# A change to a kernel

A Trainium2 kernel in Tile. Each change is traced through the code before it is run; then its result is given, and at the end why.

## The inputs

From the reference program:

~~~python
kernel_name = 'mk_macaron_d1_jaxref_r8_c379bd'
_drawn_inputs = setup_inputs
def setup_inputs(seed: int=0):
    np.random.seed(seed)
    _w = jnp.asarray
    def _L0_attn_setup():
        import jax, jax.numpy as jnp
        import numpy as np
        import math
        DIM = 128
        NUM_HEADS = 16
        HEAD_DIM = DIM // NUM_HEADS
        MAX_BIAS = 8.0
        SCALE = HEAD_DIM ** (-0.5)
        def _alibi_slopes(n):
            def pow2(n):
                start = 2.0 ** (-2.0 ** (-(math.log2(n) - 3)))
                return [start * start ** i for i in range(n)]
            if math.log2(n).is_integer():
                return pow2(n)
            c = 2 ** math.floor(math.log2(n))
            return pow2(c) + _alibi_slopes(2 * c)[0::2][:n - c]
        def _rotate_half(t):
            t1, t2 = jnp.split(t, 2, axis=-1)
            return jnp.concatenate([-t2, t1], axis=-1)
        key = jax.random.key(seed)
        k1, k2, k3, k4 = jax.random.split(key, 4)
        B, N, C = (2, 256, DIM)
        x = jax.random.normal(k1, (B, N, C), dtype=jnp.float32)
        qkv_w = jax.random.normal(k2, (3 * C, C), dtype=jnp.float32) * C ** (-0.5)
        proj_w = jax.random.normal(k3, (C, C), dtype=jnp.float32) * C ** (-0.5)
        proj_b = jax.random.normal(k4, (C,), dtype=jnp.float32) * 0.01
        slopes = jnp.asarray(np.array(_alibi_slopes(NUM_HEADS), dtype=np.float32))
        return {'x': x, 'qkv_w': qkv_w, 'proj_w': proj_w, 'proj_b': proj_b, 'slopes': slopes}
    _L0_attn_in = _L0_attn_setup()
    def _L0_ffn_setup():
        import jax, jax.numpy as jnp
        import numpy as np
        D = 128
        F = 352
        E = 8
        TOP_K = 2
        key = jax.random.key(seed)
        ks = jax.random.split(key, 6)
        std = 0.02
        x = jax.random.normal(ks[0], (2, 256, D), dtype=jnp.float32)
        router_w = jax.random.normal(ks[1], (D, E), dtype=jnp.float32) * std
        w1 = jax.random.normal(ks[2], (E, D, F), dtype=jnp.float32) * std
        v1 = jax.random.normal(ks[3], (E, D, F), dtype=jnp.float32) * std
        w2 = jax.random.normal(ks[4], (E, F, D), dtype=jnp.float32) * std
        bias = jnp.zeros((D,), dtype=jnp.float32)
        return {'x': x, 'router_w': router_w, 'w1': w1, 'v1': v1, 'w2': w2, 'bias': bias}
    _L0_ffn_in = _L0_ffn_setup()
    _d = {'L0_attn_x': _L0_attn_in['x'], 'L0_attn_qkv_w': _L0_attn_in['qkv_w'], 'L0_attn_proj_w': _L0_attn_in['proj_w'], 'L0_attn_proj_b': _L0_attn_in['proj_b'], 'L0_attn_slopes': _L0_attn_in['slopes'], 'L0_ffn_router_w': _L0_ffn_in['router_w'], 'L0_ffn_w1': _L0_ffn_in['w1'], 'L0_ffn_v1': _L0_ffn_in['v1'], 'L0_ffn_w2': _L0_ffn_in['w2'], 'L0_ffn_bias': _L0_ffn_in['bias']}
    _x0 = _d['L0_attn_x']
    _d['L0_attn_x'] = jax.random.normal(jax.random.fold_in(jax.random.key(seed), 1), (8, 256, 128), dtype=_x0.dtype)
    del _x0
    return _d
def setup_inputs(seed=0):
    import zlib
    import numpy as np
    out = dict(_drawn_inputs(seed))
    spreads = {'L0_ffn_bias': (0.0, 0.1)}
    factors = {'L0_attn_proj_b': 5.756,
     'L0_ffn_router_w': 8.0,
     'L0_ffn_w1': 8.0,
     'L0_ffn_v1': 8.0,
     'L0_ffn_w2': 8.0}
    for name, (base, spread) in spreads.items():
        noise = np.random.default_rng([zlib.crc32(name.encode()), seed]).standard_normal(out[name].shape)
        drawn = base * np.exp(spread * noise) if base else spread * noise
        out[name] = jnp.asarray(drawn.astype(out[name].dtype))
    for name, factor in factors.items():
        out[name] = (out[name] * factor).astype(out[name].dtype)
    return out
~~~

## The kernel

This version passes the check below.

~~~python
from contextlib import ExitStack
import concourse.bass as bass
import concourse.tile as tile
from concourse import mybir
from concourse.masks import make_identity
from concourse._compat import with_exitstack
F32 = mybir.dt.float32
I32 = mybir.dt.int32
AF = mybir.ActivationFunctionType
ALU = mybir.AluOpType
AX = mybir.AxisListType
P = 128
D = 128
E = 8
F = 352
NB, SEQ = 8, 256
NBLK = 4
TT = 4
TB = TT * P
H, HD = 16, 8
LN_EPS = 1e-5
C2 = 118
WW = 2 * F + 3 * D
REG = NB * SEQ + P
NT = (2 * NB * SEQ + E * (P - 1)) // P
SPARE = NT - 2 * NB * SEQ // P
ROWS = E * REG + SPARE * P
HOP = 5
@with_exitstack
def tile_macaron(
    ctx: ExitStack,
    tc: tile.TileContext,
    x: bass.AP,
    qkv_wT: bass.AP,
    proj_wT: bass.AP,
    proj_b: bass.AP,
    slopes: bass.AP,
    router_w: bass.AP,
    w1: bass.AP,
    v1: bass.AP,
    w2: bass.AP,
    bias: bass.AP,
    rope: bass.AP,
    out: bass.AP,
):
    nc = tc.nc
    xf = x.rearrange("b (n p) d -> p (b n) d", p=P)
    of = out.rearrange("b (n p) d -> p (b n) d", p=P)
    const = ctx.enter_context(tc.tile_pool(name="const", bufs=1))
    res = ctx.enter_context(tc.tile_pool(name="res", bufs=1))
    work = ctx.enter_context(tc.tile_pool(name="work", bufs=2))
    PS = bass.MemoryType.PSUM
    ps_a = ctx.enter_context(tc.tile_pool(name="ps_a", bufs=4, space=PS))
    ps_b = ctx.enter_context(tc.tile_pool(name="ps_b", bufs=2, space=PS))
    ps_c = ctx.enter_context(tc.tile_pool(name="ps_c", bufs=2, space=PS))
    dram = ctx.enter_context(tc.tile_pool(name="dram", bufs=1, space=bass.MemoryType.DRAM))
    xs0 = []
    for b in range(NBLK):
        t = res.tile([P, TT, D], F32, tag=f"x0_{b}", name=f"x0_{b}")
        nc.sync.dma_start(t, xf[:, b * TT : (b + 1) * TT, :])
        xs0.append(t)
    rw = const.tile([P, E], F32, name="rw")
    nc.scalar.dma_start(rw, router_w)
    wall = const.tile([P, E, WW], F32, name="wall")
    hb = const.tile([P, D], F32, name="hb")
    pb = const.tile([P, D], F32, name="pb")
    sl = const.tile([P, H], F32, name="sl")
    nc.gpsimd.memset(wall[:, :, 2 * F + 2 * D :], 0.0)
    nc.scalar.dma_start(hb, bias.partition_broadcast(P))
    for e in range(E):
        nc.sync.dma_start(wall[:, e, 0:F], w1[e])
        nc.scalar.dma_start(wall[:, e, F : 2 * F], v1[e])
    for e in range(E):
        for c in range(3):
            n = min(C2, F - C2 * c)
            nc.sync.dma_start(
                wall[:n, e, 2 * F + c * D : 2 * F + (c + 1) * D], w2[e, C2 * c : C2 * c + n, :]
            )
    qkvT = const.tile([P, 3 * D], F32, name="qkvT")
    nc.sync.dma_start(qkvT, qkv_wT)
    pwT = const.tile([P, D], F32, name="pwT")
    nc.sync.dma_start(pwT, proj_wT)
    cs = const.tile([P, 2, 2, 2, HD], F32, name="cs")
    nc.sync.dma_start(cs, rope.rearrange("(n p) a b d -> p n a b d", p=P))
    nc.sync.dma_start(pb, proj_b.partition_broadcast(P))
    nc.sync.dma_start(sl, slopes.partition_broadcast(P))
    ident = const.tile([P, P], F32, name="ident")
    make_identity(nc, ident)
    half = const.tile([P, TT], F32, name="half")
    nc.vector.memset(half, -0.5)
    tri = const.tile([P, E, E], F32, name="tri")
    nc.gpsimd.memset(tri, 1.0)
    nc.gpsimd.affine_select(
        out=tri, in_=tri, compare_op=ALU.is_gt, fill=0.0, base=0,
        pattern=[[1, E], [-1, E]], channel_multiplier=0,
    )
    before = const.tile([P, P], F32, name="before")
    nc.gpsimd.memset(before, 1.0)
    nc.gpsimd.affine_select(
        out=before, in_=before, compare_op=ALU.is_gt, fill=0.0, base=0,
        pattern=[[1, P]], channel_multiplier=-1,
    )
    ones = const.tile([P, P], F32, name="ones")
    nc.gpsimd.memset(ones, 1.0)
    def counting(shape, pattern, name):
        ci = const.tile(shape, I32, name=f"{name}_i")
        nc.gpsimd.iota(ci, pattern=pattern, base=0, channel_multiplier=0)
        cf = const.tile(shape, F32, name=name)
        nc.vector.tensor_copy(cf, ci)
        return cf
    regions = counting([P, E], [[REG, E]], "regions")
    steps128 = counting([P, E, 16], [[0, E], [P, 16]], "steps128")
    tiles = counting([P, NT, E], [[1, NT], [0, E]], "tiles")
    upto = const.tile([P, E, E], F32, name="upto")
    nc.gpsimd.memset(upto, 1.0)
    nc.gpsimd.affine_select(
        out=upto, in_=upto, compare_op=ALU.is_ge, fill=0.0, base=0,
        pattern=[[1, E], [-1, E]], channel_multiplier=0,
    )
    zeros = const.tile([P, D], F32, name="zeros")
    nc.gpsimd.memset(zeros, 0.0)
    hs = []
    for i in range(3):
        t = const.tile([P, 3 * C2], F32, tag=f"h{i}", name=f"h{i}")
        nc.gpsimd.memset(t[:, F:], 0.0)
        hs.append(t)
    mask = const.tile([P, 4], F32, name="mask")
    nc.vector.tensor_reduce(
        mask, ident.rearrange("p (i j d) -> p j i d", j=4, d=HD), AX.XY, ALU.add
    )
    vpad = []
    for i in range(3):
        t = const.tile([P, 2, H, 32], F32, tag=f"vp{i}", name=f"vp{i}")
        nc.gpsimd.memset(t, 0.0)
        nc.gpsimd.memset(t[:, :, :, HD : HD + 1], 1.0)
        vpad.append(t)
    strip = SEQ + P
    alibi = const.tile([P, H, strip], F32, name="alibi")
    def build_alibi():
        di = work.tile([P, strip], I32, tag="di", name="di", bufs=1)
        nc.gpsimd.iota(di, pattern=[[1, strip]], base=-P, channel_multiplier=-1)
        df = work.tile([P, 2 * SEQ], F32, tag="qkT", name="df")[:, :strip]
        nc.vector.tensor_copy(df, di)
        nc.vector.tensor_scalar(df, df, 0.0, None, ALU.min)
        for h in range(H):
            nc.gpsimd.tensor_scalar(
                alibi[:, h, :], df, sl[:, h : h + 1], 8.0, ALU.mult, ALU.mult
            )
            yield
    def run(*gens):
        for g in gens:
            for _ in g:
                pass
    def ln_stats(xt, tag, eng):
        st = work.tile([P, TT, 6], F32, tag="st", name=f"st_{tag}")
        mv = work.tile([P, TT, 2], F32, tag="mv", name=f"mv_{tag}", bufs=4)
        for t in range(TT):
            nc.vector.bn_stats(st[:, t, :], xt[:, t, :])
        for t in range(TT):
            nc.vector.bn_aggr(mv[:, t, :], st[:, t, :])
        rs = work.tile([P, TT], F32, tag="rs", name=f"rs_{tag}", bufs=4)
        nt = work.tile([P, 2, TT], F32, tag="nt", name=f"nt_{tag}", bufs=4)
        eng.tensor_scalar(nt[:, 0], mv[:, :, 1], LN_EPS, None, ALU.add)
        nc.gpsimd.tensor_tensor(rs, nt[:, 0], half, ALU.pow)
        eng.tensor_tensor(nt[:, 1], rs, rs, ALU.mult)
        eng.tensor_tensor(nt[:, 0], nt[:, 0], nt[:, 1], ALU.mult)
        eng.tensor_scalar(nt[:, 0], nt[:, 0], -0.5, 1.5, ALU.mult, ALU.add)
        eng.tensor_tensor(rs, rs, nt[:, 0], ALU.mult)
        return mv, rs
    def ln_apply(xt, stats, xn, xnT, tag, eng):
        mv, rs = stats
        for t in range(TT):
            eng.tensor_scalar(
                xn[:, t, :], xt[:, t, :], mv[:, t, 0:1], rs[:, t : t + 1],
                ALU.subtract, ALU.mult,
            )
        yield HOP
        pt = ps_b.tile([P, TB], F32, tag="B", name=f"lnT_{tag}")
        for t in range(TT):
            nc.tensor.transpose(pt[:, t * P : (t + 1) * P], xn[:, t, :], ident)
        nc.scalar.copy(xnT, pt)
        yield HOP
    class Part:
        def __init__(self, i):
            self.i = i
            self.xs = dram.tile([ROWS, D], F32, tag=f"xs{i}", name=f"xs{i}")
            self.ys = dram.tile([NT * P, D], F32, tag=f"ys{i}", name=f"ys{i}")
            self.pick = res.tile([P, NBLK, 2, TT, E], F32, tag="pick", name=f"pick{i}")
            self.row = res.tile([P, NBLK, 2, TT], I32, tag="row", name=f"row{i}")
            self.out_row = res.tile([P, NBLK, 2, TT], I32, tag="orow", name=f"orow{i}")
            apart(
                nc.scalar.dma_start(
                    self.xs[E * REG :, :].rearrange("(n p) d -> p n d", p=P),
                    zeros.unsqueeze(1).to_broadcast([P, SPARE, D]),
                ),
                f"xs{i}",
            )
            self.next = regions
            self.table = None
    def route(part, b, xn, xnT, io, tag, eng):
        pl = ps_c.tile([P, TT, E], F32, tag="C", name=f"rl_{tag}")
        for t in range(TT):
            nc.tensor.matmul(pl[:, t, :], xnT[:, t * P : (t + 1) * P], rw, start=True, stop=True)
        mx = work.tile([P, TT], F32, tag="r_mx", name=f"r_mx_{tag}")
        sc = work.tile([P, TT, E], F32, tag="r_sc", name=f"r_sc_{tag}")
        sm = work.tile([P, TT], F32, tag="r_sm", name=f"r_sm_{tag}")
        full = [P, TT, E]
        nc.vector.tensor_reduce(mx, pl, AX.X, ALU.max)
        nc.vector.tensor_tensor(sc, pl, mx.unsqueeze(2).to_broadcast(full), ALU.subtract)
        yield 2
        nc.scalar.activation(sc, sc, AF.Exp)
        yield 2
        nc.vector.tensor_reduce(sm, sc, AX.X, ALU.add)
        nc.vector.reciprocal(sm, sm)
        eng.tensor_tensor(sc, sc, sm.unsqueeze(2).to_broadcast(full), ALU.mult)
        quad = [P, TT, E, E]
        other = sc.unsqueeze(2).to_broadcast(quad)
        own = sc.unsqueeze(3).to_broadcast(quad)
        gt = work.tile(quad, F32, tag="r_gt", name=f"r_gt_{tag}")
        eq = work.tile(quad, F32, tag="r_eq", name=f"r_eq_{tag}")
        nc.vector.tensor_tensor(gt, other, own, ALU.is_gt)
        nc.vector.tensor_tensor(eq, other, own, ALU.is_equal)
        eng.tensor_tensor(eq, eq, tri.unsqueeze(1).to_broadcast(quad), ALU.mult)
        eng.tensor_tensor(gt, gt, eq, ALU.add)
        yield HOP
        rank = work.tile(full, F32, tag="r_rank", name=f"r_rank_{tag}")
        nc.vector.tensor_reduce(rank, gt, AX.X, ALU.add)
        both = work.tile(full, F32, tag="r_both", name=f"r_both_{tag}")
        nc.vector.tensor_scalar(both, rank, 1.5, None, ALU.is_lt)
        pick = part.pick[:, b]
        for k in range(2):
            eng.tensor_scalar(pick[:, k], rank, float(k), None, ALU.is_equal)
        yield HOP
        pp = ps_c.tile([P, 2, TT, E], F32, tag="C", name=f"rp_{tag}")
        nc.tensor.matmul(pp[:, 0], before, both, start=True, stop=True)
        nc.tensor.matmul(pp[:, 1], ones, both, start=True, stop=True)
        upon = work.tile([P, TT + 1, E], F32, tag="r_upon", name=f"r_upon_{tag}", bufs=3)
        for t in range(TT):
            nc.vector.tensor_tensor(
                upon[:, t + 1], part.next if t == 0 else upon[:, t], pp[:, 1, t], ALU.add
            )
        row = work.tile(full, F32, tag="r_row", name=f"r_row_{tag}")
        nc.vector.tensor_tensor(row[:, 0], pp[:, 0, 0], part.next, ALU.add)
        nc.vector.tensor_tensor(row[:, 1:], pp[:, 0, 1:], upon[:, 1:TT], ALU.add)
        part.next = upon[:, TT]
        prod = work.tile([P, 2, TT, E], F32, tag="r_prod", name=f"r_prod_{tag}")
        pair = [P, 2, TT, E]
        eng.tensor_tensor(prod, pick, row.unsqueeze(1).to_broadcast(pair), ALU.mult)
        yield HOP
        with nc.allow_low_precision("whole numbers below 2**24"):
            nc.vector.tensor_reduce(part.row[:, b], prod, AX.X, ALU.add)
        for k in range(2):
            for t in range(TT):
                ins = nc.gpsimd.indirect_dma_start(
                    out=part.xs, in_=xn[:, t, :], in_offset=None,
                    out_offset=bass.IndirectOffsetOnAxis(ap=part.row[:, b, k, t : t + 1], axis=0),
                )
                apart(ins, f"xs{part.i}")
        prod = work.tile([P, 2, TT, E], F32, tag="r_prod", name=f"r_prodw_{tag}")
        eng.tensor_tensor(prod, pick, sc.unsqueeze(1).to_broadcast(pair), ALU.mult)
        yield HOP
        nc.vector.tensor_reduce(io["wt"], prod, AX.X, ALU.add)
        yield 1
    def apart(ins, group):
        tc.declare_no_dep(ins.ins, group=group, reason="rows of their own")
        tc.add_to_no_dep_group(group, ins.ins)
    def ffn_in(i, b):
        return dict(
            wt=res.tile([P, 2, TT], F32, tag=f"wt_{b}", name=f"wt{i}_{b}"),
            xb=res.tile([P, TT, D], F32, tag=f"xb_{b}", name=f"xb{i}_{b}"),
        )
    def ffn_prep(part, b, xt, stats, io, eng):
        i = part.i
        nc.gpsimd.tensor_tensor(
            io["xb"], xt, hb.unsqueeze(1).to_broadcast([P, TT, D]), ALU.add
        )
        xn = res.tile([P, TT, D], F32, tag=f"xn_{b}", name=f"xn{i}_{b}")
        xnT = work.tile([P, TB], F32, tag="xnT", name=f"xnT{i}_{b}")
        yield from ln_apply(xt, stats, xn, xnT, f"f{i}_{b}", eng)
        yield from route(part, b, xn, xnT, io, f"f{i}_{b}", eng)
    def make_table(part):
        i = part.i
        free = work.tile([P, E], I32, tag="t_free", name=f"t_free{i}")
        nc.vector.tensor_copy(free, part.next)
        for e in range(E):
            r = nc.sync.value_load(free[0:1, e : e + 1], min_val=0, max_val=E * REG - P)
            apart(nc.sync.dma_start(part.xs[bass.ds(r, P), :], zeros), f"xs{i}")
        cnt = work.tile([P, E], F32, tag="t_cnt", name=f"t_cnt{i}")
        nc.vector.tensor_tensor(cnt, part.next, regions, ALU.subtract)
        more = work.tile([P, E, 16], F32, tag="t_more", name=f"t_more{i}", bufs=1)
        nc.vector.tensor_tensor(
            more, cnt.unsqueeze(2).to_broadcast([P, E, 16]), steps128, ALU.is_gt
        )
        nt = work.tile([P, E], F32, tag="t_nt", name=f"t_nt{i}")
        nc.vector.tensor_reduce(nt, more, AX.X, ALU.add)
        acc = work.tile([P, E, E], F32, tag="t_acc", name=f"t_acc{i}", bufs=1)
        nc.vector.tensor_tensor(
            acc, upto, nt.unsqueeze(1).to_broadcast([P, E, E]), ALU.mult
        )
        end = work.tile([P, E], F32, tag="t_end", name=f"t_end{i}")
        nc.vector.tensor_reduce(end, acc, AX.X, ALU.add)
        past = work.tile([P, NT, E], F32, tag="t_past", name=f"t_past{i}", bufs=1)
        wide = [P, NT, E]
        nc.vector.tensor_tensor(past, tiles, end.unsqueeze(1).to_broadcast(wide), ALU.is_ge)
        eid = work.tile([P, NT], F32, tag="t_eid", name=f"t_eid{i}")
        nc.vector.tensor_reduce(eid, past, AX.X, ALU.add)
        nc.vector.tensor_tensor(past, past, nt.unsqueeze(1).to_broadcast(wide), ALU.mult)
        first = work.tile([P, NT], F32, tag="t_first", name=f"t_first{i}")
        nc.vector.tensor_reduce(first, past, AX.X, ALU.add)
        nc.vector.tensor_tensor(first, tiles[:, :, 0], first, ALU.subtract)
        nc.vector.tensor_scalar(first, first, float(P), None, ALU.mult)
        table = work.tile([P, 2, NT], I32, tag="table", name=f"table{i}")
        nc.vector.scalar_tensor_tensor(
            table[:, 0], eid, float(REG), first, ALU.mult, ALU.add
        )
        nc.vector.tensor_scalar(table[:, 1], eid, float(E - 1), float(WW), ALU.min, ALU.mult)
        part.table = table
        move = work.tile([P, E], F32, tag="t_move", name=f"t_move{i}")
        nc.vector.tensor_tensor(move, end, nt, ALU.subtract)
        nc.vector.scalar_tensor_tensor(
            move, move, float(P), regions, ALU.mult, ALU.subtract
        )
        all_ = [P, NBLK * 2 * TT, E]
        pick = part.pick.rearrange("p b k t e -> p (b k t) e")
        nc.vector.tensor_tensor(pick, pick, move.unsqueeze(1).to_broadcast(all_), ALU.mult)
        by = work.tile([P, NBLK * 2 * TT], F32, tag="t_by", name=f"t_by{i}")
        nc.vector.tensor_reduce(by, pick, AX.X, ALU.add)
        nc.vector.tensor_tensor(
            part.out_row.rearrange("p b k t -> p (b k t)"),
            part.row.rearrange("p b k t -> p (b k t)"), by, ALU.add,
        )
    def ffn(part):
        i = part.i
        make_table(part)
        flat = wall.rearrange("p e w -> p (e w)")
        xts, hts, ws = {}, {}, {}
        def load(j):
            row = nc.sync.value_load(
                part.table[0:1, 0, j : j + 1], min_val=0, max_val=ROWS - P
            )
            xr = work.tile([P, D], F32, tag="xr", name=f"xr{i}_{j}", bufs=6)
            nc.sync.dma_start(xr, part.xs[bass.ds(row, P), :])
            return xr
        xrs = {j: load(j) for j in range(4)}
        def turn_x(j):
            pt = ps_b.tile([P, P], F32, tag="B", name=f"xT{i}_{j}")
            nc.tensor.transpose(pt, xrs.pop(j), ident)
            xts[j] = work.tile([P, P], F32, tag="xT", name=f"xTs{i}_{j}", bufs=3)
            nc.scalar.copy(xts[j], pt)
            ws[j] = nc.tensor.value_load(
                part.table[0:1, 1, j : j + 1], min_val=0, max_val=(E - 1) * WW
            )
        def hidden(j):
            xT = xts.pop(j)
            pg = ps_a.tile([P, F], F32, tag="A", name=f"g{i}_{j}")
            pv = ps_a.tile([P, F], F32, tag="A", name=f"v{i}_{j}")
            nc.tensor.matmul(pg, xT, flat[:, bass.ds(ws[j], F)], start=True, stop=True)
            nc.tensor.matmul(pv, xT, flat[:, bass.ds(ws[j] + F, F)], start=True, stop=True)
            gs = work.tile([P, F], F32, tag="wide", name=f"gs{i}_{j}", bufs=8)
            nc.scalar.activation(gs, pg, AF.Gelu)
            nc.vector.tensor_tensor(hs[j % 3][:, :F], gs, pv, ALU.mult)
        def turn_h(j):
            pt = ps_b.tile([P, 3, P], F32, tag="B", name=f"hT{i}_{j}")
            for c in range(3):
                nc.tensor.transpose(pt[:C2, c, :], hs[j % 3][:, c * C2 : (c + 1) * C2], ident)
            hts[j] = work.tile([P, 3, P], F32, tag="wide", name=f"hTs{i}_{j}", bufs=8)
            nc.vector.tensor_copy(hts[j][:C2], pt[:C2])
        def second(j):
            py = ps_c.tile([P, D], F32, tag="C", name=f"y{i}_{j}")
            for c in range(3):
                nc.tensor.matmul(
                    py, hts[j][:C2, c, :], flat[:C2, bass.ds(ws[j] + 2 * F + c * D, D)],
                    start=(c == 0), stop=(c == 2),
                )
            yo = work.tile([P, D], F32, tag="yo", name=f"yo{i}_{j}", bufs=4)
            nc.scalar.activation(yo, py, AF.Copy, scale=0.5)
            nc.sync.dma_start(part.ys[j * P : (j + 1) * P, :], yo)
        for j in range(NT + 3):
            if j + 4 < NT:
                xrs[j + 4] = load(j + 4)
            if j < NT:
                turn_x(j)
            if 0 <= j - 1 < NT:
                hidden(j - 1)
            if 0 <= j - 2 < NT:
                turn_h(j - 2)
            if 0 <= j - 3 < NT:
                second(j - 3)
    def ffn_sum(part, b, io, to):
        i = part.i
        yg = [
            work.tile([P, TT, D], F32, tag="yg", name=f"yg{i}_{b}_{k}") for k in range(2)
        ]
        for t in range(TT):
            for k in range(2):
                nc.gpsimd.indirect_dma_start(
                    out=yg[k][:, t, :], out_offset=None, in_=part.ys,
                    in_offset=bass.IndirectOffsetOnAxis(ap=part.out_row[:, b, k, t : t + 1], axis=0),
                )
        yield 4 * HOP
        for t in range(TT):
            for k in range(2):
                nc.vector.scalar_tensor_tensor(
                    to[:, t, :], yg[k][:, t, :], io["wt"][:, k, t : t + 1],
                    io["xb"][:, t, :] if k == 0 else to[:, t, :], ALU.mult, ALU.add,
                )
            yield 1
    ios = [ffn_in(0, b) for b in range(NBLK)]
    nc.vector.tensor_scalar(hb, hb, 0.5, None, ALU.mult)
    part0 = Part(0)
    for b in range(NBLK):
        run(ffn_prep(part0, b, xs0[b], ln_stats(xs0[b], f"f0_{b}", nc.vector), ios[b], nc.vector))
    ffn(part0)
    run(build_alibi())
    x1b, an = {}, {}
    def post1(b, eng):
        x1 = work.tile([P, TT, D], F32, tag="x1", name=f"x1_{b}")
        yield from ffn_sum(part0, b, ios[b], x1)
        x1b[b] = res.tile([P, TT, D], F32, tag=f"xb_{b}", name=f"x1b_{b}")
        an[b] = res.tile([P, TB], F32, tag=f"xnT_{b}", name=f"anT_{b}")
        nc.gpsimd.tensor_tensor(
            x1b[b], x1, pb.unsqueeze(1).to_broadcast([P, TT, D]), ALU.add
        )
        st = ln_stats(x1, f"a_{b}", eng)
        xn = work.tile([P, TT, D], F32, tag="an", name=f"an_{b}", bufs=1)
        yield from ln_apply(x1, st, xn, an[b], f"a_{b}", eng)
    seqs = {}
    def att_prep(s):
        blk, off = s // 2, (s % 2) * SEQ
        qT = work.tile([P, 4, SEQ], F32, tag="qT", name=f"qT_{s}")
        qkT = work.tile([P, 2, SEQ], F32, tag="qkT", name=f"qkT_{s}")
        vs = vpad[s % 3]
        seqs[s] = (qT, qkT, vs)
        pads = []
        for t in range(2):
            pq = ps_c.tile([P, 3 * D], F32, tag="C", name=f"qkv_{s}_{t}")
            nc.tensor.matmul(
                pq, an[blk][:, off + t * P : off + (t + 1) * P], qkvT, start=True, stop=True
            )
            nc.scalar.copy(
                vs[:, t, :, 0:HD], pq[:, 2 * D :].rearrange("p (h d) -> p h d", d=HD)
            )
            qk = work.tile([P, 2, H, HD], F32, tag="qk", name=f"qk_{s}_{t}")
            nc.scalar.copy(qk, pq[:, : 2 * D].rearrange("p (a h d) -> p a h d", a=2, d=HD))
            t1 = work.tile([P, 2, H, HD], F32, tag="t1", name=f"t1_{s}_{t}")
            t2 = work.tile([P, 2, H, HD], F32, tag="t2", name=f"t2_{s}_{t}")
            def tab(i, d0, d1):
                return cs[:, t, i, :, d0:d1].unsqueeze(2).to_broadcast([P, 2, H, d1 - d0])
            h2 = HD // 2
            nc.gpsimd.tensor_tensor(t1, qk, tab(0, 0, HD), ALU.mult)
            nc.gpsimd.tensor_tensor(t2[:, :, :, 0:h2], qk[:, :, :, h2:HD], tab(1, 0, h2), ALU.mult)
            nc.gpsimd.tensor_tensor(t2[:, :, :, h2:HD], qk[:, :, :, 0:h2], tab(1, h2, HD), ALU.mult)
            nc.gpsimd.tensor_tensor(t1, t1, t2, ALU.add)
            pads.append(t1)
            yield HOP
        pt = ps_b.tile([P, 2, SEQ], F32, tag="B", name=f"qkT_{s}")
        for a in range(2):
            for t in range(2):
                nc.tensor.transpose(
                    pt[:, a, t * P : (t + 1) * P],
                    pads[t][:, a].rearrange("p h d -> p (h d)"), ident,
                )
        nc.scalar.copy(qkT, pt)
        for j in range(4):
            nc.gpsimd.tensor_scalar(qT[:, j, :], qkT[:, 0, :], mask[:, j : j + 1], None, ALU.mult)
        yield HOP
    sb = [ps_a.tile([P, 2, SEQ], F32, tag="A", name=f"s_{i}") for i in range(4)]
    def scores(s, j, qb):
        qT, qkT, _ = seqs[s]
        for i in range(4):
            r = slice(32 * i, 32 * i + 32)
            nc.tensor.matmul(
                sb[i][:, qb, :], qT[r, j, qb * P : (qb + 1) * P], qkT[r, 1, :],
                start=True, stop=True,
            )
    def exps(j, qb, es, least):
        for i in range(4):
            h = 4 * i + j
            nc.vector.tensor_tensor_reduce(
                out=es[i][:, qb, :], in0=sb[i][:, qb, :],
                in1=alibi[:, h, P * (1 - qb) : P * (1 - qb) + SEQ],
                scale=-1.0, scalar=3.0e38, op0=ALU.add, op1=ALU.min,
                accum_out=least[:, qb, h : h + 1],
            )
            nc.scalar.activation(
                es[i][:, qb, :], es[i][:, qb, :], AF.Exp,
                bias=least[:, qb, h : h + 1], scale=-1.0,
            )
    def turn(s, j, i, es):
        pt = ps_b.tile([P, 2, SEQ], F32, tag="B", name=f"eT_{s}_{j}_{i}")
        for kc in range(2):
            for qb in range(2):
                nc.tensor.transpose(
                    pt[:, kc, qb * P : (qb + 1) * P], es[i][:, qb, kc * P : (kc + 1) * P], ident
                )
        et = work.tile([P, 2, SEQ], F32, tag="et", name=f"et_{s}_{j}_{i}", bufs=8)
        if i % 2:
            nc.scalar.copy(et, pt)
        else:
            nc.vector.tensor_copy(et, pt)
        return et
    def values(s, j, ets):
        vs = seqs[s][2]
        po = ps_c.tile([P, SEQ], F32, tag="C", name=f"o_{s}_{j}")
        for kc in range(2):
            for i in range(4):
                nc.tensor.matmul(
                    po[32 * i : 32 * (i + 1), :], vs[:, kc, 4 * i + j, :], ets[i][:, kc, :],
                    start=(kc == 0), stop=(kc == 1),
                )
        oT = work.tile([P, SEQ], F32, tag="og", name=f"og_{s}_{j}")
        nc.scalar.copy(oT, po)
        return oT
    def normalize(s, j, oT, o):
        pt = ps_b.tile([P, 2, 4, 32], F32, tag="B", name=f"ogT_{s}_{j}")
        for qb in range(2):
            nc.tensor.transpose(
                pt[:, qb, :, :].rearrange("p i d -> p (i d)"), oT[:, qb * P : (qb + 1) * P], ident
            )
        rs = work.tile([P, 2, 4], F32, tag="ars", name=f"ars_{s}_{j}")
        nc.vector.reciprocal(rs, pt[:, :, :, HD])
        nc.vector.tensor_tensor(
            o.rearrange("p q (i j d) -> p q i j d", j=4, d=HD)[:, :, :, j, :],
            pt[:, :, :, 0:HD], rs.unsqueeze(3).to_broadcast([P, 2, 4, HD]), ALU.mult,
        )
    x2 = {}
    def att_post(s, o):
        blk, t0 = s // 2, (s % 2) * 2
        if t0 == 0:
            x2[blk] = res.tile([P, TT, D], F32, tag=f"x0_{blk}", name=f"x2_{blk}")
        pt = ps_b.tile([P, SEQ], F32, tag="B", name=f"oT_{s}")
        for qb in range(2):
            nc.tensor.transpose(pt[:, qb * P : (qb + 1) * P], o[:, qb, :], ident)
        oT = work.tile([P, SEQ], F32, tag="oT", name=f"oTs_{s}")
        nc.scalar.copy(oT, pt)
        yield HOP
        pp = ps_c.tile([P, 2, D], F32, tag="C", name=f"pr_{s}")
        for qb in range(2):
            nc.tensor.matmul(
                pp[:, qb, :], oT[:, qb * P : (qb + 1) * P], pwT, start=True, stop=True
            )
        nc.vector.tensor_tensor(
            x2[blk][:, t0 : t0 + 2, :], pp, x1b[blk][:, t0 : t0 + 2, :], ALU.add
        )
        yield 1
    ios2, part1 = [], Part(1)
    def block_post(b, eng):
        st = ln_stats(x2[b], f"f1_{b}", eng)
        ios2.append(ffn_in(1, b))
        yield HOP
        yield from ffn_prep(part1, b, x2[b], st, ios2[b], eng)
    def after(s, o):
        yield from att_post(s, o)
        if s % 2 == 1:
            b = s // 2
            yield from block_post(b, nc.gpsimd if b + 1 < NBLK else nc.vector)
    side, now = [], 0
    def add(gen, first=False):
        entry = [gen, now]
        side.insert(0 if first else len(side), entry)
        return entry
    def point(n=1):
        nonlocal now
        for _ in range(n):
            now += 1
            for entry in side:
                if entry[1] <= now:
                    w = next(entry[0], None)
                    if w is None:
                        side.remove(entry)
                    else:
                        entry[1] = now + w
                    break
    def finish(entry):
        if entry in side:
            run(entry[0])
            side.remove(entry)
    run(post1(0, nc.vector), att_prep(0))
    steps = [(s, j) for s in range(NB) for j in range(4)]
    ENG = mybir.EngineType
    os, ets, summed, es = {}, {}, {}, {}
    prep = post = None
    with tc.manual_schedule(engines={ENG.PE, ENG.DVE, ENG.Activation}):
        for n in range(len(steps) + 3):
            live = n < len(steps)
            if live:
                s, j = steps[n]
                if j == 0:
                    if prep is not None:
                        finish(prep)
                    least = work.tile([P, 2, H], F32, tag="least", name=f"least_{s}")
                    os[s] = work.tile([P, 2, D], F32, tag="o", name=f"os_{s}", bufs=3)
                    if s + 1 < NB:
                        if s % 2 == 1:
                            finish(post)
                        elif s + 2 < NB:
                            post = add(post1(s // 2 + 1, nc.gpsimd))
                        prep = add(att_prep(s + 1), first=True)
                es[n] = [
                    work.tile([P, 2, SEQ], F32, tag="wide", name=f"ex_{s}_{4 * i + j}", bufs=8)
                    for i in range(4)
                ]
            new = []
            for qb in range(2):
                if live:
                    scores(s, j, qb)
                    exps(j, qb, es[n], least)
                point()
                if n - 1 in es:
                    for i in (2 * qb, 2 * qb + 1):
                        new.append(turn(*steps[n - 1], i, es[n - 1]))
                        point()
                if qb == 0 and n - 2 in ets:
                    summed[n - 2] = values(*steps[n - 2], ets.pop(n - 2))
                    point()
            if n - 3 in summed:
                ds, dj = steps[n - 3]
                normalize(ds, dj, summed.pop(n - 3), os[ds])
                if dj == 3:
                    add(after(ds, os[ds]))
            point()
            if new:
                ets[n - 1] = new
                es.pop(n - 1)
        while side:
            point()
    ffn(part1)
    for b in range(NBLK):
        y = work.tile([P, TT, D], F32, tag="x1", name=f"y_{b}")
        run(ffn_sum(part1, b, ios2[b], y))
        nc.sync.dma_start(of[:, b * TT : (b + 1) * TT, :], y)
def _rope():
    import numpy as np
    inv = (1.0 / 10000.0 ** (np.arange(0, HD, 2, dtype=np.float32) / np.float32(HD))).astype(np.float32)
    fr = (np.arange(SEQ, dtype=np.float32)[:, None] * inv[None, :]).astype(np.float64)
    sin, cos = np.sin(fr), np.cos(fr)
    cos = np.concatenate([cos, cos], axis=1)
    sin = np.concatenate([-sin, sin], axis=1)
    scale = HD ** -0.5
    table = np.stack(
        [np.stack([cos * scale, cos], axis=1), np.stack([sin * scale, sin], axis=1)], axis=1
    )
    return np.ascontiguousarray(table.astype(np.float32))
def kernel(**inputs):
    import numpy as np
    import concourse.bacc as bacc
    from concourse.bass_utils import run_bass_kernel_spmd
    nc = bacc.Bacc("TRN2", target_bir_lowering=False, num_devices=1)
    given = {k: np.asarray(v) for k, v in inputs.items()}
    laid = {
        "x": given["L0_attn_x"],
        "qkv_wT": given["L0_attn_qkv_w"].T,
        "proj_wT": given["L0_attn_proj_w"].T,
        "proj_b": given["L0_attn_proj_b"],
        "slopes": given["L0_attn_slopes"],
        "router_w": given["L0_ffn_router_w"],
        "w1": given["L0_ffn_w1"],
        "v1": given["L0_ffn_v1"],
        "w2": given["L0_ffn_w2"],
        "bias": given["L0_ffn_bias"],
        "rope": _rope(),
    }
    arrays, args = {}, []
    for name, a in laid.items():
        a = np.ascontiguousarray(a)
        arrays[f"in_{name}_dram"] = a
        args.append(
            nc.dram_tensor(
                f"in_{name}_dram", a.shape, mybir.dt.from_np(a.dtype), kind="ExternalInput"
            ).ap()
        )
    args.append(nc.dram_tensor("out_0_dram", (NB, SEQ, D), F32, kind="ExternalOutput").ap())
    with tile.TileContext(nc) as tc:
        tile_macaron(tc, *args)
    r = run_bass_kernel_spmd(nc, [arrays], core_ids=[0])
    return r.results[0]["out_0_dram"]
~~~

## The check

Each version is built for the chip and then run in the instruction-level simulator with its race detector on. The run must end, and the outputs must be finite and agree with the reference within bounds. A version can fail by a data race, a semaphore race, a deadlock, NaN or inf, wrong values, a read of memory that it has not written, or a refusal by the build. The simulator fills memory that was never written with NaN and refuses most reads of bytes that still belong to an earlier tile. Tile gives a tile its slot at its first write; tiles of one tag take their slots in the order in which the code first writes them, while other ready work may be reordered; a deadlock over slots is found when the kernel is built.

## Change 1, to the kernel above

~~~diff
--- before.py
+++ after.py
@@ -25,6 +25,8 @@
 NT = (2 * NB * SEQ + E * (P - 1)) // P
 SPARE = NT - 2 * NB * SEQ // P
 ROWS = E * REG + SPARE * P
+RW = D + 2
+TOK = NB * SEQ
 HOP = 5
 @with_exitstack
 def tile_macaron(
@@ -117,8 +119,19 @@
         out=upto, in_=upto, compare_op=ALU.is_ge, fill=0.0, base=0,
         pattern=[[1, E], [-1, E]], channel_multiplier=0,
     )
-    zeros = const.tile([P, D], F32, name="zeros")
-    nc.gpsimd.memset(zeros, 0.0)
+    blank = const.tile([P, RW], F32, name="blank")
+    nc.gpsimd.memset(blank, 0.0)
+    nc.gpsimd.iota(
+        blank[:, D : D + 1].bitcast(I32), pattern=[[0, 1]], base=2 * TOK, channel_multiplier=1
+    )
+    rows = []
+    for b in range(NBLK):
+        t = const.tile([P, 2, TT, RW], F32, tag=f"rows{b}", name=f"rows{b}")
+        nc.gpsimd.iota(
+            t[:, :, :, D : D + 1].bitcast(I32), pattern=[[TOK, 2], [P, TT], [0, 1]], base=b * TB,
+            channel_multiplier=1,
+        )
+        rows.append(t)
     hs = []
     for i in range(3):
         t = const.tile([P, 3 * C2], F32, tag=f"h{i}", name=f"h{i}")
@@ -137,9 +150,9 @@
     strip = SEQ + P
     alibi = const.tile([P, H, strip], F32, name="alibi")
     def build_alibi():
-        di = work.tile([P, strip], I32, tag="di", name="di", bufs=1)
+        di = work.tile([P, 2 * SEQ], F32, tag="yg", name="di", bufs=4)[:, :strip].bitcast(I32)
         nc.gpsimd.iota(di, pattern=[[1, strip]], base=-P, channel_multiplier=-1)
-        df = work.tile([P, 2 * SEQ], F32, tag="qkT", name="df")[:, :strip]
+        df = work.tile([P, 2 * SEQ], F32, tag="yg", name="df", bufs=4)[:, :strip]
         nc.vector.tensor_copy(df, di)
         nc.vector.tensor_scalar(df, df, 0.0, None, ALU.min)
         for h in range(H):
@@ -183,21 +196,19 @@
     class Part:
         def __init__(self, i):
             self.i = i
-            self.xs = dram.tile([ROWS, D], F32, tag=f"xs{i}", name=f"xs{i}")
-            self.ys = dram.tile([NT * P, D], F32, tag=f"ys{i}", name=f"ys{i}")
-            self.pick = res.tile([P, NBLK, 2, TT, E], F32, tag="pick", name=f"pick{i}")
-            self.row = res.tile([P, NBLK, 2, TT], I32, tag="row", name=f"row{i}")
-            self.out_row = res.tile([P, NBLK, 2, TT], I32, tag="orow", name=f"orow{i}")
+            self.xs = dram.tile([ROWS, RW], F32, tag=f"xs{i}", name=f"xs{i}")
+            self.ys = dram.tile([2 * TOK + P, D], F32, tag=f"ys{i}", name=f"ys{i}")
             apart(
                 nc.scalar.dma_start(
                     self.xs[E * REG :, :].rearrange("(n p) d -> p n d", p=P),
-                    zeros.unsqueeze(1).to_broadcast([P, SPARE, D]),
+                    blank.unsqueeze(1).to_broadcast([P, SPARE, RW]),
                 ),
                 f"xs{i}",
             )
             self.next = regions
             self.table = None
-    def route(part, b, xn, xnT, io, tag, eng):
+            self.xb, self.sums = {}, {}
+    def route(part, b, xnT, tag, eng):
         pl = ps_c.tile([P, TT, E], F32, tag="C", name=f"rl_{tag}")
         for t in range(TT):
             nc.tensor.matmul(pl[:, t, :], xnT[:, t * P : (t + 1) * P], rw, start=True, stop=True)
@@ -213,6 +224,8 @@
         nc.vector.tensor_reduce(sm, sc, AX.X, ALU.add)
         nc.vector.reciprocal(sm, sm)
         eng.tensor_tensor(sc, sc, sm.unsqueeze(2).to_broadcast(full), ALU.mult)
+        hw = work.tile(full, F32, tag="r_hw", name=f"r_hw_{tag}")
+        eng.tensor_scalar(hw, sc, 0.5, None, ALU.mult)
         quad = [P, TT, E, E]
         other = sc.unsqueeze(2).to_broadcast(quad)
         own = sc.unsqueeze(3).to_broadcast(quad)
@@ -227,7 +240,7 @@
         nc.vector.tensor_reduce(rank, gt, AX.X, ALU.add)
         both = work.tile(full, F32, tag="r_both", name=f"r_both_{tag}")
         nc.vector.tensor_scalar(both, rank, 1.5, None, ALU.is_lt)
-        pick = part.pick[:, b]
+        pick = work.tile([P, 2, TT, E], F32, tag="r_pick", name=f"r_pick_{tag}")
         for k in range(2):
             eng.tensor_scalar(pick[:, k], rank, float(k), None, ALU.is_equal)
         yield HOP
@@ -246,45 +259,41 @@
         prod = work.tile([P, 2, TT, E], F32, tag="r_prod", name=f"r_prod_{tag}")
         pair = [P, 2, TT, E]
         eng.tensor_tensor(prod, pick, row.unsqueeze(1).to_broadcast(pair), ALU.mult)
-        yield HOP
+        prodw = work.tile([P, 2, TT, E], F32, tag="r_prodw", name=f"r_prodw_{tag}")
+        eng.tensor_tensor(prodw, pick, hw.unsqueeze(1).to_broadcast(pair), ALU.mult)
+        yield HOP
+        at = work.tile([P, 2, TT], I32, tag="r_at", name=f"r_at_{tag}")
         with nc.allow_low_precision("whole numbers below 2**24"):
-            nc.vector.tensor_reduce(part.row[:, b], prod, AX.X, ALU.add)
-        for k in range(2):
-            for t in range(TT):
+            nc.vector.tensor_reduce(at, prod, AX.X, ALU.add)
+        nc.vector.tensor_reduce(rows[b][:, :, :, D + 1], prodw, AX.X, ALU.add)
+        for t in range(TT):
+            for k in range(2):
                 ins = nc.gpsimd.indirect_dma_start(
-                    out=part.xs, in_=xn[:, t, :], in_offset=None,
-                    out_offset=bass.IndirectOffsetOnAxis(ap=part.row[:, b, k, t : t + 1], axis=0),
+                    out=part.xs, in_=rows[b][:, k, t, :], in_offset=None,
+                    out_offset=bass.IndirectOffsetOnAxis(ap=at[:, k, t : t + 1], axis=0),
                 )
                 apart(ins, f"xs{part.i}")
-        prod = work.tile([P, 2, TT, E], F32, tag="r_prod", name=f"r_prodw_{tag}")
-        eng.tensor_tensor(prod, pick, sc.unsqueeze(1).to_broadcast(pair), ALU.mult)
-        yield HOP
-        nc.vector.tensor_reduce(io["wt"], prod, AX.X, ALU.add)
         yield 1
     def apart(ins, group):
         tc.declare_no_dep(ins.ins, group=group, reason="rows of their own")
         tc.add_to_no_dep_group(group, ins.ins)
-    def ffn_in(i, b):
-        return dict(
-            wt=res.tile([P, 2, TT], F32, tag=f"wt_{b}", name=f"wt{i}_{b}"),
-            xb=res.tile([P, TT, D], F32, tag=f"xb_{b}", name=f"xb{i}_{b}"),
-        )
-    def ffn_prep(part, b, xt, stats, io, eng):
+    def ffn_prep(part, b, xt, stats, eng):
         i = part.i
-        nc.gpsimd.tensor_tensor(
-            io["xb"], xt, hb.unsqueeze(1).to_broadcast([P, TT, D]), ALU.add
-        )
-        xn = res.tile([P, TT, D], F32, tag=f"xn_{b}", name=f"xn{i}_{b}")
+        xb = res.tile([P, TT, D], F32, tag=f"xb_{b}", name=f"xb{i}_{b}")
+        part.xb[b] = xb
+        nc.gpsimd.tensor_tensor(xb, xt, hb.unsqueeze(1).to_broadcast([P, TT, D]), ALU.add)
         xnT = work.tile([P, TB], F32, tag="xnT", name=f"xnT{i}_{b}")
+        xn = rows[b][:, 0, :, 0:D]
         yield from ln_apply(xt, stats, xn, xnT, f"f{i}_{b}", eng)
-        yield from route(part, b, xn, xnT, io, f"f{i}_{b}", eng)
+        nc.scalar.copy(rows[b][:, 1, :, 0:D], xn)
+        yield from route(part, b, xnT, f"f{i}_{b}", eng)
     def make_table(part):
         i = part.i
         free = work.tile([P, E], I32, tag="t_free", name=f"t_free{i}")
         nc.vector.tensor_copy(free, part.next)
         for e in range(E):
             r = nc.sync.value_load(free[0:1, e : e + 1], min_val=0, max_val=E * REG - P)
-            apart(nc.sync.dma_start(part.xs[bass.ds(r, P), :], zeros), f"xs{i}")
+            apart(nc.sync.dma_start(part.xs[bass.ds(r, P), :], blank), f"xs{i}")
         cnt = work.tile([P, E], F32, tag="t_cnt", name=f"t_cnt{i}")
         nc.vector.tensor_tensor(cnt, part.next, regions, ALU.subtract)
         more = work.tile([P, E, 16], F32, tag="t_more", name=f"t_more{i}", bufs=1)
@@ -315,20 +324,6 @@
         )
         nc.vector.tensor_scalar(table[:, 1], eid, float(E - 1), float(WW), ALU.min, ALU.mult)
         part.table = table
-        move = work.tile([P, E], F32, tag="t_move", name=f"t_move{i}")
-        nc.vector.tensor_tensor(move, end, nt, ALU.subtract)
-        nc.vector.scalar_tensor_tensor(
-            move, move, float(P), regions, ALU.mult, ALU.subtract
-        )
-        all_ = [P, NBLK * 2 * TT, E]
-        pick = part.pick.rearrange("p b k t e -> p (b k t) e")
-        nc.vector.tensor_tensor(pick, pick, move.unsqueeze(1).to_broadcast(all_), ALU.mult)
-        by = work.tile([P, NBLK * 2 * TT], F32, tag="t_by", name=f"t_by{i}")
-        nc.vector.tensor_reduce(by, pick, AX.X, ALU.add)
-        nc.vector.tensor_tensor(
-            part.out_row.rearrange("p b k t -> p (b k t)"),
-            part.row.rearrange("p b k t -> p (b k t)"), by, ALU.add,
-        )
     def ffn(part):
         i = part.i
         make_table(part)
@@ -338,13 +333,13 @@
             row = nc.sync.value_load(
                 part.table[0:1, 0, j : j + 1], min_val=0, max_val=ROWS - P
             )
-            xr = work.tile([P, D], F32, tag="xr", name=f"xr{i}_{j}", bufs=6)
+            xr = work.tile([P, RW], F32, tag="xr", name=f"xr{i}_{j}", bufs=10)
             nc.sync.dma_start(xr, part.xs[bass.ds(row, P), :])
             return xr
         xrs = {j: load(j) for j in range(4)}
         def turn_x(j):
             pt = ps_b.tile([P, P], F32, tag="B", name=f"xT{i}_{j}")
-            nc.tensor.transpose(pt, xrs.pop(j), ident)
+            nc.tensor.transpose(pt, xrs[j][:, 0:D], ident)
             xts[j] = work.tile([P, P], F32, tag="xT", name=f"xTs{i}_{j}", bufs=3)
             nc.scalar.copy(xts[j], pt)
             ws[j] = nc.tensor.value_load(
@@ -373,8 +368,13 @@
                     start=(c == 0), stop=(c == 2),
                 )
             yo = work.tile([P, D], F32, tag="yo", name=f"yo{i}_{j}", bufs=4)
-            nc.scalar.activation(yo, py, AF.Copy, scale=0.5)
-            nc.sync.dma_start(part.ys[j * P : (j + 1) * P, :], yo)
+            xr = xrs.pop(j)
+            nc.scalar.activation(yo, py, AF.Copy, scale=xr[:, D + 1 : D + 2])
+            ins = nc.gpsimd.indirect_dma_start(
+                out=part.ys, in_=yo, in_offset=None,
+                out_offset=bass.IndirectOffsetOnAxis(ap=xr[:, D : D + 1].bitcast(I32), axis=0),
+            )
+            apart(ins, f"ys{i}")
         for j in range(NT + 3):
             if j + 4 < NT:
                 xrs[j + 4] = load(j + 4)
@@ -386,51 +386,45 @@
                 turn_h(j - 2)
             if 0 <= j - 3 < NT:
                 second(j - 3)
-    def ffn_sum(part, b, io, to):
+    def ffn_sum(part, b):
         i = part.i
-        yg = [
-            work.tile([P, TT, D], F32, tag="yg", name=f"yg{i}_{b}_{k}") for k in range(2)
-        ]
-        for t in range(TT):
-            for k in range(2):
-                nc.gpsimd.indirect_dma_start(
-                    out=yg[k][:, t, :], out_offset=None, in_=part.ys,
-                    in_offset=bass.IndirectOffsetOnAxis(ap=part.out_row[:, b, k, t : t + 1], axis=0),
-                )
-        yield 4 * HOP
-        for t in range(TT):
-            for k in range(2):
-                nc.vector.scalar_tensor_tensor(
-                    to[:, t, :], yg[k][:, t, :], io["wt"][:, k, t : t + 1],
-                    io["xb"][:, t, :] if k == 0 else to[:, t, :], ALU.mult, ALU.add,
-                )
-            yield 1
-    ios = [ffn_in(0, b) for b in range(NBLK)]
+        yg = []
+        for k in range(2):
+            t = work.tile([P, TT, D], F32, tag="yg", name=f"yg{i}_{b}_{k}", bufs=4)
+            n = TOK * k + TB * b
+            eng = nc.scalar if k else nc.sync
+            eng.dma_start(t, part.ys[n : n + TB, :].rearrange("(t p) d -> p t d", p=P))
+            yg.append(t)
+        yield HOP
+        nc.vector.tensor_tensor(yg[0], yg[0], part.xb[b], ALU.add)
+        nc.vector.tensor_tensor(yg[0], yg[0], yg[1], ALU.add)
+        part.sums[b] = yg[0]
+        yield 1
     nc.vector.tensor_scalar(hb, hb, 0.5, None, ALU.mult)
     part0 = Part(0)
     for b in range(NBLK):
-        run(ffn_prep(part0, b, xs0[b], ln_stats(xs0[b], f"f0_{b}", nc.vector), ios[b], nc.vector))
+        run(ffn_prep(part0, b, xs0[b], ln_stats(xs0[b], f"f0_{b}", nc.vector), nc.vector))
     ffn(part0)
     run(build_alibi())
     x1b, an = {}, {}
     def post1(b, eng):
-        x1 = work.tile([P, TT, D], F32, tag="x1", name=f"x1_{b}")
-        yield from ffn_sum(part0, b, ios[b], x1)
+        yield from ffn_sum(part0, b)
+        x1 = part0.sums[b]
         x1b[b] = res.tile([P, TT, D], F32, tag=f"xb_{b}", name=f"x1b_{b}")
-        an[b] = res.tile([P, TB], F32, tag=f"xnT_{b}", name=f"anT_{b}")
+        an[b] = work.tile([P, TB], F32, tag="anT", name=f"anT_{b}")
         nc.gpsimd.tensor_tensor(
             x1b[b], x1, pb.unsqueeze(1).to_broadcast([P, TT, D]), ALU.add
         )
         st = ln_stats(x1, f"a_{b}", eng)
-        xn = work.tile([P, TT, D], F32, tag="an", name=f"an_{b}", bufs=1)
+        xn = work.tile([P, TT, D], F32, tag="xnT", name=f"an_{b}")
         yield from ln_apply(x1, st, xn, an[b], f"a_{b}", eng)
     seqs = {}
     def att_prep(s):
         blk, off = s // 2, (s % 2) * SEQ
         qT = work.tile([P, 4, SEQ], F32, tag="qT", name=f"qT_{s}")
-        qkT = work.tile([P, 2, SEQ], F32, tag="qkT", name=f"qkT_{s}")
+        kT = work.tile([P, SEQ], F32, tag="kT", name=f"kT_{s}")
         vs = vpad[s % 3]
-        seqs[s] = (qT, qkT, vs)
+        seqs[s] = (qT, kT, vs)
         pads = []
         for t in range(2):
             pq = ps_c.tile([P, 3 * D], F32, tag="C", name=f"qkv_{s}_{t}")
@@ -460,17 +454,17 @@
                     pt[:, a, t * P : (t + 1) * P],
                     pads[t][:, a].rearrange("p h d -> p (h d)"), ident,
                 )
-        nc.scalar.copy(qkT, pt)
+        nc.scalar.copy(kT, pt[:, 1, :])
         for j in range(4):
-            nc.gpsimd.tensor_scalar(qT[:, j, :], qkT[:, 0, :], mask[:, j : j + 1], None, ALU.mult)
+            nc.scalar.activation(qT[:, j, :], pt[:, 0, :], AF.Copy, scale=mask[:, j : j + 1])
         yield HOP
     sb = [ps_a.tile([P, 2, SEQ], F32, tag="A", name=f"s_{i}") for i in range(4)]
     def scores(s, j, qb):
-        qT, qkT, _ = seqs[s]
+        qT, kT, _ = seqs[s]
         for i in range(4):
             r = slice(32 * i, 32 * i + 32)
             nc.tensor.matmul(
-                sb[i][:, qb, :], qT[r, j, qb * P : (qb + 1) * P], qkT[r, 1, :],
+                sb[i][:, qb, :], qT[r, j, qb * P : (qb + 1) * P], kT[r, :],
                 start=True, stop=True,
             )
     def exps(j, qb, es, least):
@@ -543,12 +537,11 @@
             x2[blk][:, t0 : t0 + 2, :], pp, x1b[blk][:, t0 : t0 + 2, :], ALU.add
         )
         yield 1
-    ios2, part1 = [], Part(1)
+    part1 = Part(1)
     def block_post(b, eng):
         st = ln_stats(x2[b], f"f1_{b}", eng)
-        ios2.append(ffn_in(1, b))
-        yield HOP
-        yield from ffn_prep(part1, b, x2[b], st, ios2[b], eng)
+        yield HOP
+        yield from ffn_prep(part1, b, x2[b], st, eng)
     def after(s, o):
         yield from att_post(s, o)
         if s % 2 == 1:
@@ -626,9 +619,8 @@
             point()
     ffn(part1)
     for b in range(NBLK):
-        y = work.tile([P, TT, D], F32, tag="x1", name=f"y_{b}")
-        run(ffn_sum(part1, b, ios2[b], y))
-        nc.sync.dma_start(of[:, b * TT : (b + 1) * TT, :], y)
+        run(ffn_sum(part1, b))
+        nc.sync.dma_start(of[:, b * TT : (b + 1) * TT, :], part1.sums[b])
 def _rope():
     import numpy as np
     inv = (1.0 / 10000.0 ** (np.arange(0, HD, 2, dtype=np.float32) / np.float32(HD))).astype(np.float32)
~~~

### Trace

1. Hunks in diff order.
   - Constants: `RW = 130`, `TOK = 2048`.
   - `zeros` becomes `blank` [P,130], with an I32 index in column 128. Four `rows{b}` tiles [P,2,4,130] are added.
   - `build_alibi`: `di` and `df` move to tag `yg`, bufs=4.
   - `Part`: `xs` gets 130 columns, `ys` gets 4224 rows, and `pick`, `row` and `out_row` go.
   - `route`: `hw`, `r_pick`, `r_prodw` and `r_at` are added, and 130-wide rows are scattered.
   - `ffn_prep`: `xn` lives in `rows[b]`, with an ACT copy to half 1.
   - `make_table`: the `move`/`by` block goes.
   - `ffn`: `xr` is 130 wide with bufs=10, the scale comes from `xr`, and `ys` is written by an indirect scatter under `apart`.
   - `ffn_sum`: two plain loads and two adds.
   - `post1`: tags `anT` and `xnT`. `att_prep`: `kT`, with ACT masks.
   - Tail: output is stored from `sums`.

2. Does it fit? Bytes per partition.
   - Const: wall 34816, rows 16640, h 4248, vp 12288, alibi 24576, the rest 9608. Sum 102176.
   - Res: x0 8192 and xb 8192. Sum 16384.
   - Work, large tags: yg 8192, xnT 4096, anT 4096, xr 5200, xT 1536, wide 16384, yo 2048, qT 8192, kT 2048, qk/t1/t2 6144, et 16384, og 2048, oT 2048, o 3072. Sum 81488.
   - Work, small tags: LN 512, router 7520, table 3520, least 256, ars 64. Sum 11872.
   - Total 211920. Rounding slots to 32 bytes adds 128 in const and 400 in work (240 of it from `xr`, 520 to 544), giving 212448.
   - The Trainium skill's SBUF page gives about 208 KiB usable, 212992. A few hundred bytes remain, so it fits narrowly.

3. Are the carried indices right? `rows[b]` holds `2048*k + 128*t + 512*b + p`. For b=0, k=0, t=0 that is 0..127. For b=2, k=1, t=1 it is 3200..3327. For b=3, k=1, t=3 it is 3968..4095. `ffn_sum` reads `n = TOK*k + TB*b` as `(t p)`, the same numbering. Tokens in `xf` run `(4b+t)*128+p`, so they match.

4. Are all 130 columns written before the scatter? Columns 0:128 of half 0 come from `ln_apply`, half 1 from `nc.scalar.copy(rows[b][:, 1, :, 0:D], xn)`, column 128 from iota, and column 129 from `tensor_reduce(rows[b][:, :, :, D + 1], prodw...)`. Blank rows come from memset plus iota. No unwritten byte reaches `xr`. Small integers viewed as F32 are tiny values, and only `xr[:, 0:D]` enters the transpose.

5. Weights: `hw = 0.5*sc`, and `yo` is scaled by it per partition. Before, 0.5 was on `yo` and `wt` was applied later. The product is unchanged. `AF.Copy` takes a [P,1] pointer scale, which ACTIVATE allows. The masks in `att_prep` use the same form, reading PSUM on ACT, which is legal where GpSimd would not be.

6. `xr` lifetime: trip n loads n+4 and `second` pops n-3. At n=0, tiles 0..4 are live; at n=10, 7..14, which is eight; at the last trip only 38. Ten slots cover it.

7. Could `yg`, `xnT` or `anT` deadlock? `di`, `df` and the pair of `post1(0)` fill four yg slots. Block 1 takes the first two after the alibi products, which do not depend on it. `an[b+1]` is made during sequence 2b, while `att_prep(2b+1)` still reads `an[b]`: two slots. A third anT comes at sequence 2b+2, past those readers. In `xnT`, each tile is read one hop after its write, and blocks are added eight steps apart; one `post1` and one `ffn_prep` can each hold a slot. No cycle shows.

8. Removed blocks: `out_row` had its only reader in the old gather. `xn_{b}` is replaced by `rows[b]`, whose second use follows the part 0 scatters as a tracked overwrite. `xb` of part 0 is read by `ffn_sum` before `x1b[b]` takes its slot.

9. The `xs` group: scatter positions are distinct, and blank writes go to `part.next[e]`, 128 rows in a 2176-row region holding at most 2048 tokens. Rows stay disjoint, as `apart` claims.

10. Does the `ys` group keep the same promise? Real tokens have one destination each. Blank rows carry `base=2 * TOK, channel_multiplier=1`, which is 4096+p. The spare area gets `blank` once per 128 rows, so every spare tile names all of 4096..4223. NT is 39. Real rows number 4096, exactly 32 full tiles, and partial tails can raise the used count to 39. With eight counts not multiples of 128, each expert's last tile also ends in blank rows, naming 4096 plus a suffix. Several scatters therefore write the same DRAM bytes, whether spare tiles are many or few.

11. What orders them? `apart(ins, f"ys{i}")` removes dependencies within the group. `yo` has four slots, so scatter j waits for scatter j-4 only. With two spare tiles, j and j+1 both write rows 4096..4223 with nothing between them. Both issue from GpSimd, but the Trainium skill's DMA page says that two DMAs on one queue or engine are not ordered and that only the completion semaphore orders them. No such wait is left.

12. Does it matter for values? Every blank row is 0 times weight 0, and `ffn_sum` reads no row above 4095. The numbers stay right, yet the accesses are an unordered write pair. How the race detector treats indirect writes or declared groups is not printed.

13. Forecast: indices, values, lifetimes and space close, with space the tightest at about 544 bytes. The first fault expected is the unordered overlap of `ys` scatters on rows 4096..4223 in `ffn(part0)`. It is present on the printed lines whatever the timing, and is reported if the detector compares actual rows. Since the bytes are never read, a pass remains quite possible.

Verdict before the run: it fails with a data race (chance of passing: 46 in 100).

### Result

The version failed with a data race.

~~~text
RaceCondition: Single-core race (core 0)
WRITE(ys0_200) without proper synchronization with prior op WRITE(ys0_200) that updates DMASW2_49 to 144, but this WRITE only waited on DMASW2_49 >= 128. Both are SDMA packets (numbered per (queue, engine) ring, over the whole run, in the order their producers registered them): prior is packet #66 on SWDGE queue 0 (qPoolDynamic) engine 5; current is packet #67 on SWDGE queue 0 (qPoolDynamic) engine 0: different SDMA engines of one queue, and nothing but a waited semaphore orders packets across engines. Remedy: wait the earlier DMA's semaphore before issuing the later one, or keep every packet  [cut]
Prior Instruction I-2430 :  PL DMACopy wait:S[Activation_49]>=122 out=[dt.float32@ys0_200_set:[[128, 4224], [1, 128]]] in=[dt.float32@yo0_34_2426_set:[[128, 128], [1, 128]], dt.int32@xr0_34_2105_set+128:[[130, 128], [1, 1]], R[Pool_last_index_2428]] queue=qPoolDynamic mode=Copy oob_is_err=True cce_op=AluOpType.bypass single_packet=False ant_dge_precooked=False  update:S[DMASW2_49]+=16
Current Instruction I-2465 :  PL DMACopy wait:S[Activation_49]>=125 out=[dt.float32@ys0_200_set:[[128, 4224], [1, 128]]] in=[dt.float32@yo0_35_2461_set:[[128, 128], [1, 128]], dt.int32@xr0_35_2151_set+128:[[130, 128], [1, 1]], R[Pool_last_index_2463]] queue=qPoolDynamic mode=Copy oob_is_err=True cce_op=AluOpType.bypass single_packet=False ant_dge_precooked=False  update:S[DMASW3_49]+=16
~~~

## Trying a fix

Steps 10 and 11 found it: I-2430 scatters `yo0_34` and I-2465 scatters `yo0_35` into `ys0_200`, on engines 5 and 0, and the second waited for DMASW2_49 >= 128, not 144. `apart(ins, f"ys{i}")` promises distinct rows falsely; a repair can restore ordering.

~~~diff
--- before.py
+++ after.py
@@ -371,9 +371,8 @@
             xr = xrs.pop(j)
             nc.scalar.activation(yo, py, AF.Copy, scale=xr[:, D + 1 : D + 2])
-            ins = nc.gpsimd.indirect_dma_start(
+            nc.gpsimd.indirect_dma_start(
                 out=part.ys, in_=yo, in_offset=None,
                 out_offset=bass.IndirectOffsetOnAxis(ap=xr[:, D : D + 1].bitcast(I32), axis=0),
             )
-            apart(ins, f"ys{i}")
         for j in range(NT + 3):
             if j + 4 < NT:
~~~

Without the declaration, Tile sees two writes of `part.ys` and makes each scatter wait for the full completion of the previous one, so rows 4096..4223 are never written by two scatters in flight. No tile is added, so the space total stays 212448 bytes and the row indices are unchanged. The chain holds `yo` and `xr` slots longer but closes no cycle. The main risk is a later fault that this early stop hid, in the attention part or part 1. Chance of passing: 87 in 100.

The patched version passed the check.

The run confirms that a wait between the `ys` scatters removes the race and that the values agree; the patched version was not run on a chip. The patch cures the fault but orders more than needed: scatters whose rows are disjoint now wait too. It gives up the overlap the change declared in `ffn`. Giving each padded tile dump rows of its own in a larger `ys` would make the `apart` promise true instead.

## Why change 1 failed

The deciding rule is on the Trainium skill's DMA page: nothing orders DMAs across engines, and only the full completion semaphore shows that the earlier data has landed. Before the change, each store went to its own block `part.ys[j * P : (j + 1) * P, :]`, with no `apart` on `ys`.

On a chip the order is equally open. By the code, both writers store zeros (zero input, zero scale) into rows that `ffn_sum` never reads, so the output would not suffer (not run).

The trace in hindsight. The forecast was right. Steps 10 and 11 decided it. One detail in step 10 is false: tails "naming 4096 plus a suffix". The blank starts at `part.next`, so a tail tile names a prefix beginning at 4096, which makes any two partly filled tiles collide at row 4096. The first result settles step 12's doubt: the detector does report indirect writes inside a declared group. The values of the failing version were not shown by its run; those of the patched version agree with the reference, which bears out steps 3 to 5. Both versions were built, so the space sufficed, as step 2 reckoned.

To carry over. When a scatter is declared free of dependencies, list the destinations of its padding rows as well as its real ones. A dump row shared by several scatters that no other wait orders is a race even if nobody reads it.
